# Adjacency-weighted attention over normalised rows with projection and residual output

A Trainium2 kernel in raw Bass, and a series of changes to it. Each change is traced through the code, then its result is given.

The kernel walks 32 row blocks of 128 rows against 8 key groups of 512 keys, which makes 256 steps in passes of 16; `run` unrolls the first passes, loops over the middle with `Fori` and unrolls the end. TensorE forms scores and value sums as three-term products of fp16 high and low halves, VectorE applies the shift, the adjacency tile and the row maximum, ScalarE makes high halves and exponentials, and GpSimd computes row scales and mixes. From pass 2 on, steps 6 to 9 of a pass use a Strassen-like scheme whose factors, four of them built by `make_factor` in `XF`, the sync engine stores in the DRAM tensor `kt` and later reloads into four ring slots laid over key groups 6 and 7 of `Kbuf`. Every engine runs the same `step` schedule with lags, and hand-placed semaphores order all buffers.

## The inputs

The reference program's inputs, by name, type and shape:

~~~text
x: float32 [4096, 512]
adj: float32 [4096, 4096]
L0_gnn_key: float32 [4096, 512]
L0_gnn_value: float32 [4096, 512]
L0_gnn_Wq: float32 [512, 512]
L0_gnn_bq: float32 [512]
L0_gnn_Wk: float32 [512, 512]
L0_gnn_bk: float32 [512]
L0_gnn_Wv: float32 [512, 512]
L0_gnn_bv: float32 [512]
L0_gnn_Wm: float32 [512, 512]
L0_gnn_bm: float32 [512]
~~~

## The kernel

This version passes the check below. Parts that the changes do not touch are left out, as marked.

~~~python
import concourse.bass as bass
from concourse import mybir
from contextlib import ExitStack
def adjacency_attention(nc, x, adj, key, value, Wq, bq, Wk, bk, Wv, bv, Wm, bm, out):
    fp32 = mybir.dt.float32
    fp16 = mybir.dt.float16
    bf16 = mybir.dt.bfloat16
    i32 = mybir.dt.int32
    ALU = mybir.AluOpType
    ACT = mybir.ActivationFunctionType
    X = mybir.AxisListType.X
    ABSMAX = bass.bass_isa.ReduceOp.absmax
    P = 128
    N, D = x.shape
    M = key.shape[0]
    ND = D // P
    CW = 512
    CM = CW // P
    NC = M // CW
    NB = N // P
    STEPS = NB * NC
    PASS = 2 * NC
    NPASS = STEPS // PASS
    LAG_P = 9
    LAG_V = 11
    NPAIR = NC // 2
    ADJ_SLOTS = 2
    EPS = 1e-5
    ROOT = float(N) ** 0.5
    TOP = 8192.0
    TOPQ = TOP / 2
    PSCALE = 16384.0
    EXPONENT = 0x7F800000
    assert ROOT == 64.0 and NC == 8 and N % (2 * P) == 0 and M % CW == 0 and D == 4 * P
    ctx = ExitStack()
    with ctx:
        def sb(name, shape, dt=fp32):
            return ctx.enter_context(nc.sbuf_tensor(name, shape, dt))
        def sem(name):
            return ctx.enter_context(nc.semaphore(name))
# ... lines 41 to 57 left out
        EARLY = {"bqc": ND, "bkc": ND, "bvc": ND, "ksum": NC, "vsum": NC + 2, "wmax": 5, "wpart": 2 * ND, "bdot": ND + 1}
        SMALL = {"ast": 7, "vb": 8, "bn": 6, "mv": 2, "rstd": 3, "qst": 6, "qfirst": 6, "rsum": 3}
# ... lines 60 to 63 left out
        def small_of(name, table, kept):
            at = sum(list(table.values())[:list(table).index(name)]) + (P if kept is early else 0)
            return kept[:, at:at + table[name]]
# ... lines 67 to 70 left out
        FACTORS = ["B11", "B21", "B22", "T1", "T2", "T3", "T4"]
        kt = nc.dram_tensor("key_factors", [len(FACTORS), P, 4 * CW], fp16, kind="Internal")
# ... lines 73 to 81 left out
        def bank(name):
            return ctx.enter_context(nc.psum_tensor(name, [P, 512], fp32))
        S = [bank("S0"), bank("S1")]
        R = ctx.enter_context(nc.psum_tensor("R", [P, 4, 512], fp32))
        W, O, M0 = [R[:, 0, :], bank("W1")], [R[:, 1, :], R[:, 2, :]], R[:, 3, :]
        M1 = bank("M1")
        z0, z1 = Zbuf[:, 0, :], Zbuf[:, 1, :]
        def weight(z, at):
            return z[:, at:at + ND * D].rearrange("p (k d) -> p k d", k=ND)
        Wq_sb, Wk_sb = weight(z0, 0), weight(z0, ND * D)
# ... lines 92 to 99 left out
        FIRST_KEYS, ADJ_TURN = 2, 5
        FILLS = ["A"] * ND
# ... lines 102 to 104 left out
        RING = [W[0], O[0], O[1], M0]
        ROUND = {0: [W[0], O[0], O[1], S[0]], 1: [W[0], O[0], O[1], S[0]], 2: [W[0], O[0], O[1], S[1]]}
        B_BANKS = [M1, W[0], O[1], M0]
        def bank_of(n):
            if FILLS[n] == "B":
                return B_BANKS[n - FILLS.index("B")]
            return ROUND.get(n // ND, RING)[n % ND]
        def pair_of_banks(n):
            h = 1 if FILLS[n] == "B" else n % ND // 2
            return R[:, 2 * h:2 * h + 2, :].rearrange("p b n -> p (b n)")
        def last_in_bank(n):
            return max((k for k in range(n) if bank_of(k) is bank_of(n)), default=None)
        def read_by_act(n):
            return FILLS[n] == "Wm^T"
        def reads(n, by_act):
            return sum(read_by_act(k) == by_act for k in range(n + 1))
        def last_fill(what):
            return max(n for n, f in enumerate(FILLS) if f == what)
        V_SQUARES = [0, 0, 0, 1, 2, 3, 4, 6, 10]
        V_TILES = [0] * 10 + [4 * n for n in range(1, 9)]
# ... lines 125 to 130 left out
        HS = 512.0
        def k_stage(g):
            return Kbuf[:, g * 2048:(g + 1) * 2048].rearrange("p (j d) -> p j d", j=CM)
        def k_pair(g, half, s, n=1):
            at = (g * 2 + half) * ND * CW + s * CW
            return Kbuf[:, :].bitcast(fp16)[:, at:at + n * CW]
        V_PARTS = [(g * CM, CM) for g in range(NC - 1)] + [(M // P - 4, 2), (M // P - 2, 1), (M // P - 1, 1)]
        WM_STEP, SUM_STEP, BIAS_STEP, B_STEPS, B_OUT = 6, 7, 10, {7: 0, 8: 1, 9: 2, 10: 3}, (10, 11)
        VB_LARGEST, VB_SCALES = 8, 9
        V_LOADS = [(2,), (3,), (4, 5), (6, 7, 8, 9)]
        def v_stage(j, n=1):
            if j >= M // P - 2:
                return (xr, osb)[j - (M // P - 2)][:, :]
            return Vbuf[:, (j + 2) * D:(j + 2 + n) * D]
        def v_pair(j, half):
            at = (2 * j + half) * D
            return Vbuf[:, :].bitcast(fp16)[:, at:at + D]
        FIRST_ORDER, SECOND_ORDER = [0, 1, 2, 3, 4, 5, 7, 6], [6, 7, 0, 1, 2, 3, 4, 5]
        ONE, TWO = 7, 6
        def group_at(i, j):
            if isinstance(i, int) and i + j // PASS <= 0:
                return j % NC
            return (FIRST_ORDER if j % PASS < NC else SECOND_ORDER)[j % NC]
        def tile_of(i, j):
            g = group_at(i, j)
            return Zbuf[:, j // NC % 2, g * CW:(g + 1) * CW]
        def ring(q, h, s):
            at = (NC - 2) * 2 * ND * CW + (q * 4 + h * 2 + s) * CW
            return Kbuf[:, :].bitcast(fp16)[:, at:at + CW]
        def ring_slot(q):
            at = (NC - 2) * 2 * ND * CW + q * 4 * CW
            return Kbuf[:, :].bitcast(fp16)[:, at:at + 4 * CW]
        SUM_U, SUM_W = Zbuf[:, 1, ONE * CW:(ONE + 1) * CW], Zbuf[:, 1, TWO * CW:(TWO + 1) * CW]
        FULL_1, FULL_2 = Zbuf[:, 1, TWO * CW:(TWO + 1) * CW], Zbuf[:, 1, ONE * CW:(ONE + 1) * CW]
        mixes = Zbuf[:, 0, (NC - 2) * CW:NC * CW]
        qS = Zbuf[:, 1, 0:2 * CW].bitcast(fp16).rearrange("p (h s n) -> p h s n", h=2, s=2 * ND)
        UNIT = NC - 2
        XF = W[0]
        CHAIN = {"T1": 3, "T2": 2, "T4": 2, "T3": 3}
        PIECES = [(t, s) for s in range(2) for t in CHAIN]
        def chain_before(m):
            return sum(CHAIN[t] for t, _ in PIECES[:m])
        def top_bank(what):
            return {"A": W[1], "VB": O[0]}.get(what, M1)
        def blk(ap, s):
            return ap[:, s * P:(s + 1) * P]
# ... lines 177 to 252 left out
        Q_SMALL = 5
        TOPS = {"A": 1, "K0": 2, "K1": 3, "K2": 4, "K3": 5, "VB": 6}
        KPAIRS = {"K0": (0, 1), "K1": (1, 2), "K2": (2, 3), "K3": (3, 4)}
        def wait(eng, s, v):
            if not (isinstance(v, int) and v <= 0):
                eng.wait_ge(s, v)
        class Step:
            def __init__(self, i, j):
# ... lines 261 to 266 left out
                self.has_max = t >= 1 and (not late or t - 1 < STEPS)
                self.has_P = t >= LAG_P and (not late or t - LAG_P < STEPS)
                self.has_V = t >= LAG_V and (not late or t - LAG_V < STEPS)
                self.i = i
                if fixed and self.t < NC:
                    self.pb, self.pc = 1, self.t - 1
                elif fixed and self.t < NC + 5:
                    self.pb, self.pc = 2, self.t - NC
                elif self.c >= 5:
                    self.pb, self.pc = self.b + 2, self.c - 5
                else:
                    self.pb, self.pc = self.b + 1, self.c + 3
                self.n = self.pb + 1
                self.has_prep = not late or self.pb < NB
                self.has_next = not late or b + 1 < NB
# ... lines 282 to 289 left out
                self.splits_q = self.pc == 4
                self.g = group_at(i, j)
                self.in_slot = NC * (j // NC) + self.g if fixed and i == 1 else j
                self.strassen = self.has_scores and (not fixed or i >= 2)
                self.unit = j - UNIT if self.strassen and UNIT <= j < UNIT + 4 else None
                self.unit_before = 3 * (i - 2)
                self.making = j if fixed and i == 1 else j - PASS if fixed and i == 0 else None
                self.adj_n = (PASS // ADJ_SLOTS) * i + j // ADJ_SLOTS
        def by_pool(j):
            return j % 4 == 3 and j > 3
        def in_pairs(eng, j):
            n = sum(by_pool(k) == by_pool(j) for k in range(j + 1))
            eng.wait_ge(v_ready2 if by_pool(j) else v_ready, n)
        LAST = LAG_V + 5
        SECOND_ROW = 9
        def second(s):
            u = s.j - LAG_P
            return u % 2 == 1 and not (isinstance(s.t, int) and s.t - LAG_P < SECOND_ROW)
        def spare(u):
            return isinstance(u, int) and u >= STEPS - NC and u // 2 % 2 == 0
        def spares(u):
            return sum(spare(k) for k in range(u % 2, u, 2)) if isinstance(u, int) else 0
        def slot_of(u, turn):
            if spare(u):
                return adjb[:, turn, :].bitcast(fp16).rearrange("p (h m n) -> p h m n", h=2, m=CM)
            return pT[:, turn, :, :, :]
        def landed(eng, u, turn, before):
            if spare(u):
                wait(eng, pT_spare[turn], 16 * (spares(u) + before))
            else:
                wait(eng, pT_in[turn], 16 * (u // 2 - spares(u) + before))
        def last_out(s):
            return isinstance(s.t, int) and s.b - 2 == NB - 1
        def rows_p(s):
            if spare(s.t - LAG_P):
                return qT[:, (s.j - LAG_P) % 2, :, :, :].rearrange("p h s n -> p h (s n)")
            return osb[:, :].bitcast(fp16).rearrange("p (h n) -> p h n", h=2) if second(s) else ph[:, :, :]
        FIRST = 2
        def run(engine, step):
            for i in range(FIRST):
                for j in range(PASS):
                    step(Step(i, j))
            with engine.Fori(FIRST, NPASS - 1) as i:
                for j in range(PASS):
                    step(Step(i, j))
            for j in range(PASS):
                step(Step(NPASS - 1, j))
            for j in range(LAST):
                step(Step(NPASS, j))
        block = ctx.enter_context(nc.Block())
        @block.sync
        def _(sp):
            def load_adj(b, c, slot):
                sp.dma_start(adjb[:, slot, :], adj[bass.ds(b * P, P), c * CW:(c + 1) * CW])\
                    .then_inc(adj_in[slot], 16)
# ... lines 345 to 351 left out
            for g in range(NC):
                if g == ADJ_TURN:
                    for t in range(ADJ_SLOTS):
                        load_adj(0, t, t)
                sp.dma_start(k_stage(g), kv[g, :, :, :]).then_inc(k_in[g], 16)
            def load_factor(what, q):
                sp.dma_start(ring_slot(q), kt[FACTORS.index(what), :, :]).then_inc(kr_in[q], 16)
            def load_values(parts):
                for g in parts:
                    j, m = V_PARTS[g]
                    sp.dma_start(v_stage(j, m).rearrange("p (j d) -> p j d", j=m), vv[:, j:j + m, :]).then_inc(v_in[g], 16)
            sp.dma_start(Wm_sb, Wm.rearrange("(k p) d -> p k d", p=P)).then_inc(m_in, 16)
            sp.dma_start(Wv_sb, Wv.rearrange("(p k) d -> p k d", k=ND)).then_inc(wv_in, 16)
            load_values([0, 1])
            sp.wait_ge(dot_done, 1)
            sp.dma_start(xq[:, :], x[P:2 * P, :]).then_inc(x_in, 16)
            sp.dma_start(obias[:, :], bm.partition_broadcast(P)).then_inc(bm_in, 16)
            def step(s):
                if s.unit == 0:
                    wait(sp, unit_mm, s.unit_before + 1)
                    load_factor("B22", 0)
                    wait(sp, unit_mm, s.unit_before + 2)
                    load_factor("T3", 1)
                if s.unit == 1:
                    wait(sp, scores_done, s.t)
                    load_factor("T4", 2)
                if s.has_scores and s.more_adj:
                    wait(sp, z1_ready, s.t + 1)
                    sp.sem_inc(slot_seen, 1)
                    load_adj(s.b + (s.c + ADJ_SLOTS) // NC, group_at(s.i, s.j + ADJ_SLOTS), s.j % ADJ_SLOTS)
                rows = row[:, :, :].rearrange("p h d -> p (h d)")
                if s.pc == 2 and s.has_prep:
                    wait(sp, h_split, s.n - 1)
                    sp.sem_inc(split_seen, 1)
                    wait(sp, outp_done, s.n - 4)
                    sp.sem_inc(slot_seen, 1)
                    sp.dma_start_transpose(ho[:, :, :, :].rearrange("p h s n -> p (h s) n"), rows).then_inc(h_in, 16)
                if s.has_P:
                    u = s.j - LAG_P
                    wait(sp, p_lo, s.t - LAG_P + 1)
                    sp.sem_inc(split_seen, 1)
                    turn = s.t - LAG_P
                    if not isinstance(s.t, int) or turn < STEPS - NC:
# ... lines 395 to 401 left out
                if s.c == 4 and s.has_out and not last_out(s):
                    wait(sp, o_split, s.b - 1)
                    sp.sem_inc(split_seen, 1)
                    if s.has_next:
                        wait(sp, qp_done, s.b + 2)
                        sp.sem_inc(slot_seen, 1)
                    sp.dma_start_transpose(ho[:, :, :, :].rearrange("p h s n -> p (h s) n"), rows).then_inc(o_in, 16)
                if s.splits_q and s.has_prep:
                    wait(sp, q_split, s.n - 1)
                    sp.sem_inc(split_seen, 1)
                    wait(sp, scores_done, NC * (s.n - 2))
                    sp.sem_inc(slot_seen, 1)
                    sp.dma_start_transpose(qT[:, 1 - s.p, :, :, :].rearrange("p h s n -> p (h s) n"), rows).then_inc(q_in, 16)
                    if s.more_x:
                        sp.dma_start(xq[:, :], x[bass.ds((s.pb + 1) * P, P), :]).then_inc(x_in, 16)
                first_out = isinstance(s.t, int) and s.b == 2
                if s.c == first_out and s.has_out:
                    o = s.b - 2
                    if first_out:
                        in_pairs(sp, M // P - 2)
                    wait(sp, stored, 16 * o)
                    sp.dma_start(xr[:, :], x[bass.ds(o * P, P), :]).then_inc(x2_in, 16)
                if isinstance(s.t, int) and s.t < len(V_LOADS):
                    load_values(V_LOADS[s.t])
                if s.making is not None:
                    if 0 <= s.making < 3:
                        factor, g, at = (("B11", ONE, 0), ("B21", ONE, 2), ("B22", TWO, 2))[s.making]
                        src = Kbuf[:, :].bitcast(fp16)[:, g * 2 * ND * CW:(g + 1) * 2 * ND * CW]\
                            .rearrange("p (h n) -> p h n", h=2)[:, :, at * CW:(at + 2) * CW]
                        sp.dma_start(kt[FACTORS.index(factor), :, :].rearrange("p (h n) -> p h n", h=2), src).then_inc(kb_stored, 16)
                    if s.making >= 0:
                        (t, part), half = PIECES[s.making // 2], s.making % 2
                        dst = kt[FACTORS.index(t), :, :].rearrange("p (h s n) -> p h s n", h=2, s=2)
                        sp.wait_ge(kt_lo, s.making + 1)
                        sp.dma_start(dst[:, :, part, half * 256:(half + 1) * 256], tb[:, :, :]).then_inc(kt_stored, 16)
                if s.strassen and s.j < 4:
                    if s.j == 0:
                        sp.wait_ge(kb_stored, 16 * 3)
                        sp.wait_ge(kt_stored, 16 * 2 * len(PIECES))
                        wait(sp, scores_done, PASS * (s.i - 1) + UNIT + 4)
                    load_factor(("B11", "T2", "B21", "T1")[s.j], s.j)
                if s.c == 7 and s.has_out:
                    o = s.b - 2
                    if last_out(s):
                        for h in range(2):
                            sp.wait_ge(res_ready, o + 1 + h)
                            sp.dma_start(out[o * P:(o + 1) * P, h * 256:(h + 1) * 256], xr[:, h * 256:(h + 1) * 256]).then_inc(stored, 16)
# ... lines 449 to 454 left out
        def _(pool):
# ... lines 456 to 460 left out
            def identity(nth):
                pool.memset(ident[:, :], 0.0).then_inc(ident_ready, 1)
                pool.wait_ge(ident_ready, 2 * nth - 1)
                pool.affine_select(out=ident[:, :], in_=ident[:, :], compare_op=ALU.not_equal, fill=1.0,
                                   base=0, pattern=[[-1, P]], channel_multiplier=1).then_inc(ident_ready, 1)
            identity(1)
            def rstd_of(n):
                wait(pool, stats_ready, n)
                nc.gpsimd.tensor_tensor(rstd[:, 0:1], mv[:, 1:2], eps[:, :], ALU.add).then_inc(var_ready, 1)
                wait(pool, var_ready, n)
                nc.gpsimd.tensor_tensor(rstd[:, 1:2], rstd[:, 0:1], mhalf[:, :], ALU.pow).then_inc(root_ready, 1)
                wait(pool, root_ready, n)
                nc.gpsimd.tensor_tensor(rstd[:, 2:3], rstd[:, 1:2], hscale[:, :], ALU.mult).then_inc(rstd_ready, 1)
# ... lines 474 to 496 left out
            def root_of(what):
                pool.wait_ge(wide_done, TOPS[what])
                nc.gpsimd.tensor_tensor(gmax[0:1, 5:6], gmax[0:1, 2:3] if what == "VB" else gmax[0:1, 6:7], half[0:1, :], ALU.pow)\
                    .then_inc(top_ready, 1)
# ... lines 501 to 518 left out
            def row_mixes(i):
                wait(pool, q_in, 16 * (2 * i + 1))
                wait(pool, p_lo, PASS * (i - 1) + NC + 2)
                for p, full in enumerate((FULL_1, FULL_2)):
                    hi, lo = [qT[:, p, h, :, :].rearrange("p s n -> p (s n)") for h in range(2)]
# ... lines 524 to 528 left out
                nc.gpsimd.tensor_tensor(s3, a11, a21, ALU.subtract)
                wait(pool, s_steps, 4 * (i - 2) + 3)
                nc.gpsimd.tensor_tensor(s2, s1, a11, ALU.subtract).then_inc(s_steps, 1)
                wait(pool, s_steps, 4 * (i - 2) + 4)
                nc.gpsimd.tensor_tensor(s4, a12, s2, ALU.subtract).then_inc(s_made, 1)
            def step(s):
                if s.pc == 0 and s.has_prep:
                    rstd_of(s.n)
                if isinstance(s.t, int):
                    if s.t == 0:
                        root_of("K2")
                    if s.t == 1:
                        first_row_units(2)
                    if s.t == 2:
                        root_of("K3")
                    if s.t == 3:
                        first_row_units(3)
                    if s.t == VB_LARGEST:
                        root_of("VB")
                if isinstance(s.t, int) and s.t == SUM_STEP:
                    pool.wait_ge(wm_seen, 1)
                    pool.wait_ge(start_act, ND)
                    pool.wait_ge(w_sum, 1)
                    for k in range(ND):
                        weighted_sum(sum_o, term_o, WmT[:, k, :], k, bvc, o_sum)
                if isinstance(s.t, int) and s.t == VB_SCALES:
                    pool.wait_ge(v_small, 4)
                    for j in filter(by_pool, range(M // P)):
                        nc.gpsimd.tensor_scalar(v_stage(j), v_stage(j), v_scale, None, ALU.mult).then_inc(v_scaled, 1)
                for half in range(2):
                    for j in v_tiles(s, half):
                        if by_pool(j):
                            pool.wait_ge(v_hi, j + 1)
                            nc.gpsimd.tensor_tensor(v_pair(j, 1), v_stage(j), v_pair(j, 0), ALU.subtract)\
                                .then_inc(v_ready2, 1)
                if isinstance(s.t, int) and s.t == STEPS - PASS:
                    pool.wait_ge(kt_stored, 16 * 2 * len(PIECES))
                    identity(2)
                if s.c == 2 and s.has_out:
                    wait(pool, x2_in, 16 * (s.b - 1))
                    if isinstance(s.t, int) and s.b == 2:
                        pool.wait_ge(bias_read, 1)
                    nc.gpsimd.tensor_tensor(xr[:, :], xr[:, :], obias[:, :], ALU.add).then_inc(xr_ready, 1)
                if s.strassen and s.j == 3:
                    row_mixes(s.i)
            run(pool, step)
        @block.tensor
        def _(pe):
            def split_product(ps, lhs, rhs, start, stop, added=False):
                nc.tensor.matmul(ps, lhs[0], rhs[0], start=start, stop=False, skip_group_check=added)
                nc.tensor.matmul(ps, lhs[0], rhs[1], start=False, stop=False, skip_group_check=added)
                return nc.tensor.matmul(ps, lhs[1], rhs[0], start=False, stop=stop, skip_group_check=added)
            def transpose_x(n):
                wait(pe, xs_ready, n)
                wait(pe, q_ready, n - 1)
                for s in range(ND):
                    last = nc.tensor.transpose(blk(M0, s), blk(xq, s), ident[:, :])
                last.then_inc(xT_done, 1)
            def project_q(n, out_before):
                if isinstance(n, int) and n == 1:
                    pe.wait_ge(hT_ready, 1)
                else:
                    wait(pe, h_in, 16 * (n - 1))
                wait(pe, res_ready, out_before)
                for s in range(ND):
# ... lines 594 to 596 left out
            def transpose_q():
                pe.wait_ge(q_scaled, 1)
                for s in range(ND):
                    last = nc.tensor.transpose(blk(M0, s), blk(qrow, s), ident[:, :])
                last.then_inc(qTp_done, 1)
            def flat_max(what, part, cols):
                pe.wait_ge(part_max, TOPS[what])
                if what == "VB":
                    pe.wait_ge(start_dve, reads(last_fill(NC - 1), False))
                M1 = top_bank(what)
                for c in range(cols):
# ... lines 608 to 627 left out
            def filled(last):
                nonlocal fill
                last.then_inc(start_mm, 1)
                fill += 1
# ... lines 632 to 637 left out
            def product_b(k):
                if k == 0:
                    pe.wait_ge(start_act, ND)
                    pe.wait_ge(wv_in, 16)
                    pe.wait_ge(start_dve, reads(last_fill(NC - 1), False))
                for s in range(ND):
                    last = nc.tensor.matmul(bank_of(fill + s)[:, :], Wv_sb[:, k, s * P:(s + 1) * P], WmT[:, k, :],
# ... lines 645 to 649 left out
            def skip_fill():
                nonlocal fill
                fill += 1
            def transpose_wm():
                pe.wait_ge(m_in, 16)
                wmv = Wm_sb.rearrange("f s (e k) -> f s k e", k=ND)
                for k in range(ND):
# ... lines 657 to 659 left out
                    filled(last)
            def sum_over_partitions(ps, part):
                return nc.tensor.matmul(ps, ones.to_broadcast([P, P]), part, start=True, stop=True)
            def out_bias():
# ... lines 664 to 674 left out
            def unread(n):
                for _ in range(n):
                    nc.tensor.matmul(S[1][:, 0:P], ident[:, :], ident[:, :], start=True, stop=True)
# ... lines 678 to 711 left out
            transpose_q()
            spread_max("K1")
            transpose_key(1)
            pe.wait_ge(w_sum, 1)
            pe.wait_ge(aside_read, 2)
            sum_over_partitions(wrow[:, :], sum_w).then_inc(aside_mm, 1)
            def unit_product(ps, lhs, q, start):
                for f in range(2):
                    last = split_product(ps[:, :], [lhs[:, h, f, :] for h in range(2)], [ring(q, h, f) for h in range(2)],
                                         start and f == 0, f == 1, added=not start)
                return last
            def step(s):
                if s.has_scores:
                    if s.c == 0:
                        if isinstance(s.t, int) and s.t == 0:
                            pe.wait_ge(q_ready, 1)
                        wait(pe, q_in, 16 * s.b)
                    if isinstance(s.t, int) and s.t < NC:
                        pe.wait_ge(start_dve, reads(last_fill(s.t), False))
                    if s.unit is None:
                        wait(pe, z1_ready, s.t - 1)
# ... lines 733 to 736 left out
                    elif s.unit == 0:
                        wait(pe, z1_ready, s.t - 1)
                        wait(pe, kr_in[0], 32 * (s.i - 2) + 16)
                        unit_product(S[s.j % 2], qT[:, 0, :, 0:2, :], 0, True).then_inc(unit_mm, 1)
                        wait(pe, kr_in[1], 32 * (s.i - 2) + 16)
                        wait(pe, s_ready, s.i - 1)
                        unit_product(W[0], qS[:, :, 2:4, :], 1, True).then_inc(unit_mm, 1)
                        wait(pe, kr_in[2], 32 * (s.i - 2) + 16)
                        wait(pe, p1_ready, s.i - 1)
                        unit_product(S[s.j % 2], qT[:, 0, :, 2:4, :], 2, False).then_inc(scores_done, 1)
                    elif s.unit == 1:
                        wait(pe, z1_ready, s.t - 1)
                        wait(pe, kr_in[3], 16 * (s.i - 1))
                        unit_product(S[s.j % 2], qS[:, :, 0:2, :], 3, True).then_inc(unit_mm, 1)
                    elif s.unit == 2:
                        wait(pe, kr_in[1], 32 * (s.i - 1))
                        unit_product(W[0], qS[:, :, 4:6, :], 1, True).then_inc(scores_done, 1)
                    else:
                        wait(pe, z1_ready, s.t)
                        wait(pe, kr_in[2], 32 * (s.i - 1))
                        unit_product(W[0], qT[:, 1, :, 2:4, :], 2, False).then_inc(scores_done, 1)
                if isinstance(s.t, int):
                    if s.t == 0:
# ... lines 760 to 778 left out
                if s.has_V:
# ... lines 780 to 784 left out
                    if jw % NC == 0:
                        wait(pe, o_split, s.b - 2)
                        if isinstance(s.t, int) and s.t < LAG_V + PASS:
                            pe.wait_ge(bias_read, 1)
                            if s.t > LAG_V:
                                pe.wait_ge(start_dve, reads(len(FILLS) - 1, False))
                    if isinstance(s.t, int) and s.t < LAG_V + NC:
                        for m in range(CM):
                            in_pairs(pe, (s.t - LAG_V) * CM + m)
                    for m in range(CM):
                        if s.unit == 1 and m == CM - 1:
                            wait(pe, mixed, 2 * (s.i - 1))
                            wait(pe, kr_in[0], 32 * (s.i - 1))
                            unit_product(S[s.j % 2], qS[:, :, 6:8, :], 0, False).then_inc(scores_done, 1)
                        tile = group_at(s.i, jw) * CM + m
                        last = split_product(O[(jw // NC) % 2][:, :], [slot_of(s.t - LAG_V, jw % 2)[:, h, m, :] for h in range(2)],
# ... lines 801 to 803 left out
                if s.pc == 3 and s.has_prep:
                    if isinstance(s.t, int) and s.t < NC:
                        pe.wait_ge(k_small, 4 * NPAIR)
                    elif isinstance(s.t, int) and s.t < PASS:
                        pe.wait_ge(start_dve, reads(FILLS.index("B"), False))
                    project_q(s.n, s.n - 4)
                if s.c == 3 and s.has_out and last_out(s):
# ... lines 811 to 816 left out
                if s.c == 6 and s.has_out and last_out(s):
                    for h, ps in enumerate((M1, O[1 - s.p])):
                        pe.wait_ge(res_ready, s.b - 2)
                        for f in range(ND):
                            if h == 0 and f % 2 == 0:
                                pe.wait_ge(last_lo, f // 2 + 1)
                            last = split_product(ps[:, 0:256], [ho[:, k, f, :] for k in range(2)],
                                                 [B_sb[:, k, f, h * 256:(h + 1) * 256] for k in range(2)], f == 0, f == ND - 1)
                        last.then_inc(outp_done, 1)
                if s.c == 6 and s.has_out and not last_out(s):
                    wait(pe, o_in, 16 * (s.b - 1))
# ... lines 828 to 839 left out
            def h_T(n, out_before):
                wait(act, xT_done, n)
                wait(act, outp_done, out_before)
                nc.scalar.activation(ho[:, 0, :, :].rearrange("p s n -> p (s n)"), M0[:, :], ACT.Copy).then_inc(h_hi, 1)
            def q_high(n, p):
                wait(act, qTp_done, n)
                nc.scalar.activation(qT[:, p, 0, :, :].rearrange("p s n -> p (s n)"), M0[:, :], ACT.Copy).then_inc(q_hi, 1)
# ... lines 847 to 852 left out
            def high_of_pair(dst, scale):
                nonlocal fill
                nc.scalar.activation(dst, pair_of_banks(fill), ACT.Copy, scale=scale).then_inc(start_hi, 2)
                fill += 2
# ... lines 857 to 888 left out
            def high_b_of(k):
                nonlocal fill
                nc.scalar.activation(B_sb[:, 0, k, :], bank_of(fill)[:, :], ACT.Copy, scale=b_scale).then_inc(start_hi, 1)
                fill += 1
# ... lines 893 to 1008 left out
        def _(dve):
            def row_stats(n):
                wait(dve, x_in, 16 * n)
                nc.vector.bn_stats(bn[:, :], xq[:, :]).then_inc(bn_ready, 1)
            def mean_var():
                nc.vector.bn_aggr(mv[:, :], bn[:, :]).then_inc(stats_ready, 1)
            def normalise(n):
                wait(dve, stats_ready, n)
                nc.vector.tensor_scalar(xq[:, :], xq[:, :], mv[:, 0:1], 0.0, ALU.subtract, ALU.max).then_inc(xn_ready, 1)
            def row_dot(n, qst=qst):
                nc.vector.tensor_tensor_reduce(out=xq[:, :], in0=xq[:, :], in1=wrow[:, :], scale=1.0, scalar=0.0, op0=ALU.mult,
                                               op1=ALU.add, accum_out=qst[:, 4:5]).then_inc(dot_done, 1)
# ... lines 1021 to 1040 left out
            def row_mix(n, scale, qst=qst):
                wait(dve, dot_done, n)
                nc.vector.tensor_scalar(qst[:, 5:6], qst[:, 4:5], scale, qk, ALU.mult, ALU.add).then_inc(mix_ready, 1)
# ... lines 1044 to 1058 left out
            def q_low(n, p):
                wait(dve, q_hi, n)
                nc.vector.tensor_tensor(qT[:, p, 1, :, :].rearrange("p s n -> p (s n)"), M0[:, :],
                                        qT[:, p, 0, :, :].rearrange("p s n -> p (s n)"), ALU.subtract).then_inc(q_ready, 1)
# ... lines 1063 to 1094 left out
            def largest_keys(what, a, b):
                nc.vector.tensor_reduce(kst[:, 6, a:b], ksum[:, 2 * a:2 * b].rearrange("p (a b) -> p a b", b=2), X, ALU.max)\
                    .then_inc(part_max, 1)
# ... lines 1098 to 1118 left out
            def low_of_pair(high, low, scale):
# ... lines 1120 to 1123 left out
                fill += 2
            def largest(at, weights):
                for n, w in enumerate(weights):
                    last = nc.vector.tensor_reduce(wmax[:, at + n:at + n + 1], w.rearrange("p k d -> p (k d)"), X,
                                                   ALU.max, apply_absolute_value=True)
                return last
            def widest_product(what, cols):
                widest(what, cols).then_inc(wide_done, 1)
                dve.wait_ge(wide_done, TOPS[what])
                nc.vector.tensor_tensor(gmax[0:1, 4:5], gmax[0:1, 0:1], gmax[0:1, 1:2], ALU.mult).then_inc(top_ready, 1)
            dve.wait_ge(bcol_mm, 1)
            nc.vector.tensor_copy(early[:, P:P + 3 * ND].rearrange("p (b k) -> p k b", b=3),
                                  M0[:, 0:3 * ND].rearrange("p (k b) -> p k b", b=3)).then_inc(bcol, 1)
            dve.wait_ge(bcol, 1)
            nc.vector.tensor_tensor(bdot[:, 0:ND], bqc, bkc, ALU.mult).then_inc(bdot_ready, 1)
            dve.wait_ge(bdot_ready, 1)
            nc.vector.tensor_reduce(bdot[:, ND:ND + 1], bdot[:, 0:ND], X, ALU.add).then_inc(bdot_ready, 1)
            for k in range(ND):
# ... lines 1142 to 1187 left out
            def skip_wm():
                nonlocal fill
                fill += ND
            def add_bias():
                dve.wait_ge(bm_in, 16)
                dve.wait_ge(bias_mm, 1)
                nc.vector.tensor_tensor(obias[:, :], O[0][:, :], obias[:, :], ALU.add).then_inc(bias_read, 1)
# ... lines 1195 to 1199 left out
            def make_factor(m):
                t, f = PIECES[m]
                b11, b12, b21, b22 = [[k_pair(g, h, f + at) for h in range(2)] for at in (0, 2) for g in (ONE, TWO)]
                terms = {"T1": [(b12[0], b11[0], ALU.subtract), (None, b12[1], ALU.add), (None, b11[1], ALU.subtract)],
                         "T2": [(b22[0], None, ALU.subtract), (None, b22[1], ALU.add)],
                         "T4": [(b21[0], None, ALU.subtract), (None, b21[1], ALU.add)],
                         "T3": [(b22[0], b12[0], ALU.subtract), (None, b22[1], ALU.add), (None, b12[1], ALU.subtract)]}
                wait(dve, kt_lo, 2 * m)
                for k, (first, second, op) in enumerate(terms[t]):
                    wait(dve, x_step, chain_before(m) + k)
                    nc.vector.tensor_tensor(XF[:, :], XF[:, :] if first is None else first,
                                            XF[:, :] if second is None else second, op).then_inc(x_step, 1)
            def tile_max(s):
                if s.has_max:
                    if not s.has_scores:
                        wait(dve, drop_ready, s.t)
                    q, c = (s.j - 1) // NC % 2, group_at(s.i, s.j - 1)
                    last = tile_of(s.i, s.j - 1)
                    nc.vector.tensor_tensor_reduce(out=last, in0=drop[:, :], in1=last, scale=1.0, scalar=-3.4e38,
                                                   op0=ALU.add, op1=ALU.max, accum_out=cmx[:, q, c:c + 1])\
                        .then_inc(cmax_ready, 1)
                    if s.c == 0:
                        wait(dve, cmax_ready, s.t)
                        nc.vector.tensor_reduce(smx[:, q, 0:NPAIR], cmx[:, q, :].rearrange("p (a b) -> p a b", b=2), X, ALU.max)\
                            .then_inc(rowmax_ready, 1)
                        wait(dve, exp_done, NPAIR * (s.b - 2))
                        nc.vector.tensor_copy(smx[:, q, NPAIR:2 * NPAIR], unit[:, q, :]).then_inc(smax_ready, 1)
                        wait(dve, rowmax_ready, 3 * s.b - 2)
                        nc.vector.tensor_tensor(smx[:, q, 0:NPAIR], smx[:, q, 0:NPAIR], unit[:, q, :], ALU.mult).then_inc(rowmax_ready, 1)
                        wait(dve, rowmax_ready, 3 * s.b - 1)
                        nc.vector.tensor_reduce(smx[:, q, 2 * NPAIR:2 * NPAIR + 1], smx[:, q, 0:NPAIR], X, ALU.max).then_inc(rowmax_ready, 1)
                        wait(dve, rowmax_ready, 3 * s.b)
                        nc.vector.tensor_scalar(smx[:, q, 2 * NPAIR + 1:2 * NPAIR + 2], smx[:, q, 2 * NPAIR:2 * NPAIR + 1], -1.0, None,
                                                ALU.mult).then_inc(smax_ready, 1)
            def step(s):
                r = s.p
                z = tile_of(s.i, s.j)
                if s.unit == 0:
                    wait(dve, p1_ready, s.i - 1)
                    wait(dve, unit_mm, s.unit_before + 2)
                    nc.vector.tensor_tensor(SUM_U, W[0][:, :], SUM_U, ALU.add).then_inc(mixed, 1)
                if s.unit == 1:
                    wait(dve, unit_mm, s.unit_before + 3)
                    wait(dve, drop_ready, s.t)
                    wait(dve, mixed, 2 * (s.i - 2) + 1)
                    nc.vector.tensor_tensor(SUM_W, S[s.j % 2][:, :], SUM_U, ALU.add).then_inc(mixed, 1)
                    tile_max(s)
                if s.has_scores:
                    if isinstance(s.t, int) and s.t < NC:
                        dve.wait_ge(first_units, 2 * (s.c // 2 + 1))
# ... lines 1250 to 1257 left out
                    wait(dve, adj_in[s.j % ADJ_SLOTS], 16 * (s.adj_n + 1))
                    wait(dve, p_lo, s.t - PASS - s.j + s.in_slot + 1)
                    wait(dve, drop_ready, s.t)
                    shift = rs[:, r, 3, s.g // 2:s.g // 2 + 1]
                    if not s.unit:
# ... lines 1263 to 1265 left out
                    else:
                        bank, other = ((S[s.j % 2], SUM_U), (W[0], SUM_W), (W[0], SUM_U))[s.unit - 1]
                        wait(dve, mixed, 2 * (s.i - 1))
                        nc.vector.scalar_tensor_tensor(out=z, in0=bank[:, :], scalar=shift, in1=other,
                                                       op0=ALU.add, op1=ALU.add).then_inc(y_ready, 1)
                        wait(dve, y_ready, s.unit_before + s.unit)
                        nc.vector.tensor_tensor(z, z, adjb[:, s.j % ADJ_SLOTS, :], ALU.mult).then_inc(z1_ready, 1)
                if s.unit != 1:
                    tile_max(s)
                if isinstance(s.t, int):
# ... lines 1276 to 1281 left out
                    if s.t == VB_LARGEST:
                        dve.wait_ge(v_sum, len(V_PARTS))
                        nc.vector.tensor_reduce(wmax[:, 4:5], vsum[:, :], X, ALU.max).then_inc(part_max, 1)
                if s.pc == 0 and s.has_prep:
# ... lines 1286 to 1295 left out
                if s.making is not None and s.making >= 0:
                    dve.wait_ge(kt_hi, s.making + 1)
                    half = s.making % 2
                    nc.vector.tensor_tensor(tb[:, 1, :], XF[:, half * 256:(half + 1) * 256], tb[:, 0, :], ALU.subtract).then_inc(kt_lo, 1)
                if isinstance(s.t, int) and s.t < NC - FIRST_KEYS:
                    key_low(s.t + FIRST_KEYS)
# ... lines 1302 to 1310 left out
                if s.has_scores:
# ... lines 1312 to 1314 left out
                    nc.vector.tensor_scalar(drop[:, :], drop[:, :], rs[:, r, 1, s.g // 2:s.g // 2 + 1], rs[:, r, 2, s.g // 2:s.g // 2 + 1], ALU.is_lt, ALU.mult)\
                        .then_inc(drop_ready, 1)
                if isinstance(s.t, int) and s.t == B_OUT[0]:
                    for k in range(2):
# ... lines 1319 to 1335 left out
                    if s.t == VB_LARGEST:
                        widest_product("VB", 3)
                if s.pc == 0 and s.has_prep:
                    mean_var()
                if s.pc == 1 and s.has_prep:
                    normalise(s.n)
                if s.making is not None and s.making % 2 == 1 and -1 <= s.making < 2 * len(PIECES) - 2:
                    make_factor((s.making + 1) // 2)
                if s.c == 3 and s.has_out:
                    o, q = s.b - 2, s.p
                    wait(dve, exp_done, NPAIR * (o + 1))
                    nc.vector.tensor_reduce(rsum[:, 0:1], psums[:, q, :], X, ALU.add).then_inc(rsum_ready, 1)
                    wait(dve, rsum_ready, 3 * o + 1)
# ... lines 1349 to 1366 left out
                if s.pc == 1 and s.has_prep:
                    wait(dve, h_hi, s.n)
                    wait(dve, rstd_ready, s.n)
                    nc.vector.scalar_tensor_tensor(out=row[:, 1, :], in0=xq[:, :], scalar=rstd[:, 2:3], in1=row[:, 0, :],
                                                   op0=ALU.mult, op1=ALU.subtract).then_inc(h_split, 1)
                if s.pc == 2 and s.has_prep:
                    wait(dve, h_split, s.n - 1)
                    row_dot(s.n)
                if s.pc == 3 and s.has_prep:
# ... lines 1376 to 1378 left out
                if s.splits_q and s.has_prep:
                    wait(dve, q_hi, s.n)
                    nc.vector.tensor_tensor(row[:, 1, :], xq[:, :], row[:, 0, :], ALU.subtract).then_inc(q_split, 1)
                if s.c == 6 and s.has_out:
                    wait(dve, outp_done, s.b - 1)
                    wait(dve, xr_ready, s.b - 1)
                    if isinstance(s.t, int):
                        dve.wait_ge(ounit_ready, 1)
                    if last_out(s):
                        for h, ps in enumerate((M1, O[1 - s.p])):
                            dve.wait_ge(outp_done, NB + h)
                            cols = slice(h * 256, (h + 1) * 256)
                            nc.vector.scalar_tensor_tensor(out=xr[:, cols], in0=ps[:, 0:256], scalar=ounit[:, :], in1=xr[:, cols],
# ... lines 1392 to 1396 left out
_INS = ["x", "adj", "L0_gnn_key", "L0_gnn_value", "L0_gnn_Wq", "L0_gnn_bq", "L0_gnn_Wk", "L0_gnn_bk",
        "L0_gnn_Wv", "L0_gnn_bv", "L0_gnn_Wm", "L0_gnn_bm"]
_OUTS = [((4096, 512), "float32")]
def kernel(**inputs):
# ... lines 1401 to 1406 left out
    for name in _INS:
        a = _np.ascontiguousarray(inputs[name])
        arrays[f"in_{name}_dram"] = a
        args.append(nc.dram_tensor(f"in_{name}_dram", a.shape, _mybir.dt.from_np(a.dtype), kind="ExternalInput").ap())
    for i, (shape, dtype) in enumerate(_OUTS):
        dt = _mybir.dt.from_np(_np.dtype(dtype))
        args.append(nc.dram_tensor(f"out_{i}_dram", shape, dt, kind="ExternalOutput").ap())
# ... lines 1414 to 1417 left out
~~~

## The check

Each version is built for the chip and then run in the instruction-level simulator with its race detector on. The run must end, and the outputs must be finite and agree with the reference within bounds. A version can fail by a data race (a PSUM bank conflict among them), a semaphore race, a deadlock, NaN or inf, wrong values, a read of memory that it has not written, or a refusal by the build. The simulator fills memory that was never written with NaN and refuses most reads of bytes that still belong to an earlier tile.

## Change 1, to the kernel above

~~~diff
--- before.py
+++ after.py
@@ -164,7 +164,7 @@
         FULL_1, FULL_2 = Zbuf[:, 1, TWO * CW:(TWO + 1) * CW], Zbuf[:, 1, ONE * CW:(ONE + 1) * CW]
         mixes = Zbuf[:, 0, (NC - 2) * CW:NC * CW]
         qS = Zbuf[:, 1, 0:2 * CW].bitcast(fp16).rearrange("p (h s n) -> p h s n", h=2, s=2 * ND)
-        UNIT = NC - 2
+        UNIT, MAKE_STEP = NC - 2, 19
         XF = W[0]
         CHAIN = {"T1": 3, "T2": 2, "T4": 2, "T3": 3}
         PIECES = [(t, s) for s in range(2) for t in CHAIN]
@@ -270,8 +270,10 @@
                 self.i = i
                 if fixed and self.t < NC:
                     self.pb, self.pc = 1, self.t - 1
-                elif fixed and self.t < NC + 5:
+                elif fixed and self.t < 14:
                     self.pb, self.pc = 2, self.t - NC
+                elif fixed and self.t < 21:
+                    self.pb, self.pc = 3, self.t - 14
                 elif self.c >= 5:
                     self.pb, self.pc = self.b + 2, self.c - 5
                 else:
@@ -293,7 +295,7 @@
                 self.strassen = self.has_scores and (not fixed or i >= 2)
                 self.unit = j - UNIT if self.strassen and UNIT <= j < UNIT + 4 else None
                 self.unit_before = 3 * (i - 2)
-                self.making = j if fixed and i == 1 else j - PASS if fixed and i == 0 else None
+                self.making = self.t - MAKE_STEP if fixed and MAKE_STEP - 1 <= self.t < MAKE_STEP + 2 * len(PIECES) else None
                 self.adj_n = (PASS // ADJ_SLOTS) * i + j // ADJ_SLOTS
         def by_pool(j):
             return j % 4 == 3 and j > 3
@@ -324,7 +326,7 @@
             if spare(s.t - LAG_P):
                 return qT[:, (s.j - LAG_P) % 2, :, :, :].rearrange("p h s n -> p h (s n)")
             return osb[:, :].bitcast(fp16).rearrange("p (h n) -> p h n", h=2) if second(s) else ph[:, :, :]
-        FIRST = 2
+        FIRST = 3
         def run(engine, step):
             for i in range(FIRST):
                 for j in range(PASS):
@@ -356,6 +358,13 @@
                 sp.dma_start(k_stage(g), kv[g, :, :, :]).then_inc(k_in[g], 16)
             def load_factor(what, q):
                 sp.dma_start(ring_slot(q), kt[FACTORS.index(what), :, :]).then_inc(kr_in[q], 16)
+            def h_T(s):
+                wait(sp, h_split, s.n - 1)
+                sp.sem_inc(split_seen, 1)
+                wait(sp, outp_done, s.n - 4)
+                sp.sem_inc(slot_seen, 1)
+                sp.dma_start_transpose(ho[:, :, :, :].rearrange("p h s n -> p (h s) n"), row[:, :, :].rearrange("p h d -> p (h d)"))\
+                    .then_inc(h_in, 16)
             def load_values(parts):
                 for g in parts:
                     j, m = V_PARTS[g]
@@ -367,9 +376,13 @@
             sp.dma_start(xq[:, :], x[P:2 * P, :]).then_inc(x_in, 16)
             sp.dma_start(obias[:, :], bm.partition_broadcast(P)).then_inc(bm_in, 16)
             def step(s):
+                rows = row[:, :, :].rearrange("p h d -> p (h d)")
+                if s.pc == 2 and s.has_prep and not (isinstance(s.t, int) and s.t < PASS):
+                    h_T(s)
                 if s.unit == 0:
                     wait(sp, unit_mm, s.unit_before + 1)
                     load_factor("B22", 0)
+                    sp.wait_ge(kt_stored, 16 * 2 * len(PIECES))
                     wait(sp, unit_mm, s.unit_before + 2)
                     load_factor("T3", 1)
                 if s.unit == 1:
@@ -424,8 +437,8 @@
                 if isinstance(s.t, int) and s.t < len(V_LOADS):
                     load_values(V_LOADS[s.t])
                 if s.making is not None:
-                    if 0 <= s.making < 3:
-                        factor, g, at = (("B11", ONE, 0), ("B21", ONE, 2), ("B22", TWO, 2))[s.making]
+                    if s.making in (1, 3, 5):
+                        factor, g, at = (("B11", ONE, 0), ("B21", ONE, 2), ("B22", TWO, 2))[s.making // 2]
                         src = Kbuf[:, :].bitcast(fp16)[:, g * 2 * ND * CW:(g + 1) * 2 * ND * CW]\
                             .rearrange("p (h n) -> p h n", h=2)[:, :, at * CW:(at + 2) * CW]
                         sp.dma_start(kt[FACTORS.index(factor), :, :].rearrange("p (h n) -> p h n", h=2), src).then_inc(kb_stored, 16)
@@ -437,9 +450,15 @@
                 if s.strassen and s.j < 4:
                     if s.j == 0:
                         sp.wait_ge(kb_stored, 16 * 3)
-                        sp.wait_ge(kt_stored, 16 * 2 * len(PIECES))
+                        sp.wait_ge(x_step, chain_before(7))
                         wait(sp, scores_done, PASS * (s.i - 1) + UNIT + 4)
-                    load_factor(("B11", "T2", "B21", "T1")[s.j], s.j)
+                    if s.j == 1:
+                        sp.wait_ge(kt_stored, 16 * 10)
+                    if s.j == 2:
+                        sp.wait_ge(x_step, chain_before(8))
+                    if s.j == 3:
+                        sp.wait_ge(kt_stored, 16 * 12)
+                    load_factor(("B21", "T1", "B11", "T2")[s.j], (2, 3, 0, 1)[s.j])
                 if s.c == 7 and s.has_out:
                     o = s.b - 2
                     if last_out(s):
@@ -532,7 +551,7 @@
                 wait(pool, s_steps, 4 * (i - 2) + 4)
                 nc.gpsimd.tensor_tensor(s4, a12, s2, ALU.subtract).then_inc(s_made, 1)
             def step(s):
-                if s.pc == 0 and s.has_prep:
+                if s.pc == 0 and s.has_prep and isinstance(s.t, int) and s.t < NC:
                     rstd_of(s.n)
                 if isinstance(s.t, int):
                     if s.t == 0:
@@ -561,6 +580,8 @@
                             pool.wait_ge(v_hi, j + 1)
                             nc.gpsimd.tensor_tensor(v_pair(j, 1), v_stage(j), v_pair(j, 0), ALU.subtract)\
                                 .then_inc(v_ready2, 1)
+                if s.pc == 0 and s.has_prep and not (isinstance(s.t, int) and s.t < NC):
+                    rstd_of(s.n)
                 if isinstance(s.t, int) and s.t == STEPS - PASS:
                     pool.wait_ge(kt_stored, 16 * 2 * len(PIECES))
                     identity(2)
@@ -1339,7 +1360,7 @@
                     mean_var()
                 if s.pc == 1 and s.has_prep:
                     normalise(s.n)
-                if s.making is not None and s.making % 2 == 1 and -1 <= s.making < 2 * len(PIECES) - 2:
+                if s.making is not None and s.making % 2 == 1 and s.making < 2 * len(PIECES) - 2:
                     make_factor((s.making + 1) // 2)
                 if s.c == 3 and s.has_out:
                     o, q = s.b - 2, s.p
~~~

The change starts factor making at step 18 through `MAKE_STEP`, raises `FIRST` to 3, reschedules row preparation, adds an `h_T` helper, moves later `rstd_of` calls and reorders the factor loads. Two things are to be checked: whether each row block adds 16 to `h_in` exactly once, as `project_q` counts, and whether ring slots are reloaded only after `make_factor` has read the keys beneath them.

In the new schedule a fixed step from 14 to 20 has `pb` 3 and `pc` equal to `t - 14`, so step 16 has `pc` 2 and `n` 4. Steps 3 and 10 transposed blocks 2 and 3 once each, leaving `h_in` at 32. Step 16 is not below `PASS`, so the top of the sync `step` calls `h_T(s)`, which writes all of `ho` and raises `h_in` to 48.

The old block `if s.pc == 2 and s.has_prep:` still stands lower in the same step. It repeats `h_split` ≥ 3, already passed, and `outp_done` ≥ 0, which `wait` skips. It then starts a second transpose into `ho` with nothing that waits for 48. Two DMAs write `ho` unordered, and `h_in` ends at 64, the count `project_q(5)` expects.

Ring slots 2 and 3 lie over group `ONE`, slots 0 and 1 over `TWO`. `x_step` ≥ 17 covers pieces 0 to 6, and piece 7 reads only `TWO`, whose slots wait for 20. That place holds; the double write of `ho` does not.

Verdict: it fails with a data race.

Result: the version failed with a data race.

~~~text
RaceCondition: Single-core race (core 0)
WRITE(ho) without proper synchronization with prior op WRITE(ho) that updates h_in to 48, but this WRITE only waited on h_in >= 32. Both are SDMA packets (numbered per (queue, engine) ring, over the whole run, in the order their producers registered them): prior is packets on HWDGE queue of SP (qSPDynamicHW) engines 0,1,2,3,4,5,6,7,8,9,10,11,12,13,14,15 (#62 on engine 0); current is packets on HWDGE queue of SP (qSPDynamicHW) engines 0,1,2,3,4,5,6,7,8,9,10,11,12,13,14,15 (#64 on engine 0): the two DMAs spray these bytes over their engines differently (or the simulator does not know which engin [cut]
[cut]
~~~

## Change 2, to the kernel above

~~~diff
--- before.py
+++ after.py
@@ -1211,7 +1211,7 @@
                                             XF[:, :] if second is None else second, op).then_inc(x_step, 1)
             def tile_max(s):
                 if s.has_max:
-                    if not s.has_scores:
+                    if not s.has_scores or s.unit == 1:
                         wait(dve, drop_ready, s.t)
                     q, c = (s.j - 1) // NC % 2, group_at(s.i, s.j - 1)
                     last = tile_of(s.i, s.j - 1)
@@ -1240,7 +1240,6 @@
                     nc.vector.tensor_tensor(SUM_U, W[0][:, :], SUM_U, ALU.add).then_inc(mixed, 1)
                 if s.unit == 1:
                     wait(dve, unit_mm, s.unit_before + 3)
-                    wait(dve, drop_ready, s.t)
                     wait(dve, mixed, 2 * (s.i - 2) + 1)
                     nc.vector.tensor_tensor(SUM_W, S[s.j % 2][:, :], SUM_U, ALU.add).then_inc(mixed, 1)
                     tile_max(s)
~~~

The change moves unit 1's wait on `drop_ready` from before the `SUM_W` addition to inside `tile_max`. Two things are to be checked: whether the `SUM_W` addition touches nothing that the `drop_ready` wait had ordered, and whether `tile_max` in unit 1 still reads `drop` only after `drop_ready` has reached `s.t`.

In unit 1, `j` = 7, the addition reads `S[1]` and `SUM_U` and writes `SUM_W`. TensorE's product into `S[1]` raises `unit_mm` to `s.unit_before + 3`, and unit 0's addition into `SUM_U` raises `mixed` to `2 * (s.i - 2) + 1`. Both waits still stand ahead of the addition. `drop_ready` is raised by VectorE's `tensor_scalar` on `drop`, which is none of the three operands. The tiles that `tile_max` and the scoring code handle at `j` = 5 to 7 have `j // NC % 2` = 0, so they lie in half 0 of `Zbuf`, while `SUM_U` and `SUM_W` lie in half 1. The addition loses no ordering it needs.

`drop_ready` rises once per scoring step, so a count of `s.t` means that `drop` of step `t - 1` is written. In unit 1 the condition `not s.has_scores or s.unit == 1` is true, so `wait(dve, drop_ready, s.t)` runs inside `tile_max`, ahead of the reduce with `in0=drop[:, :]`. The later `if s.unit != 1:` keeps `tile_max` to one call per step. The read stays ordered.

Verdict: it passes the check.

Result: the version passed the check.

## Change 3, to the kernel above

~~~diff
--- before.py
+++ after.py
@@ -424,8 +424,8 @@
                 if isinstance(s.t, int) and s.t < len(V_LOADS):
                     load_values(V_LOADS[s.t])
                 if s.making is not None:
-                    if 0 <= s.making < 3:
-                        factor, g, at = (("B11", ONE, 0), ("B21", ONE, 2), ("B22", TWO, 2))[s.making]
+                    if s.making in (1, 3, 5):
+                        factor, g, at = (("B11", ONE, 0), ("B21", ONE, 2), ("B22", TWO, 2))[s.making // 2]
                         src = Kbuf[:, :].bitcast(fp16)[:, g * 2 * ND * CW:(g + 1) * 2 * ND * CW]\
                             .rearrange("p (h n) -> p h n", h=2)[:, :, at * CW:(at + 2) * CW]
                         sp.dma_start(kt[FACTORS.index(factor), :, :].rearrange("p (h n) -> p h n", h=2), src).then_inc(kb_stored, 16)
@@ -437,9 +437,15 @@
                 if s.strassen and s.j < 4:
                     if s.j == 0:
                         sp.wait_ge(kb_stored, 16 * 3)
-                        sp.wait_ge(kt_stored, 16 * 2 * len(PIECES))
+                        sp.wait_ge(x_step, chain_before(7))
                         wait(sp, scores_done, PASS * (s.i - 1) + UNIT + 4)
-                    load_factor(("B11", "T2", "B21", "T1")[s.j], s.j)
+                    if s.j == 1:
+                        sp.wait_ge(kt_stored, 16 * 10)
+                    if s.j == 2:
+                        sp.wait_ge(x_step, chain_before(8))
+                    if s.j == 3:
+                        sp.wait_ge(kt_stored, 16 * 12)
+                    load_factor(("B21", "T1", "B11", "T2")[s.j], (2, 3, 0, 1)[s.j])
                 if s.c == 7 and s.has_out:
                     o = s.b - 2
                     if last_out(s):
~~~

The change spreads the three B-factor stores over makings 1, 3 and 5, reorders the first four factor loads, and replaces the full `kt_stored` wait with partial `x_step` and `kt_stored` waits. Two things are to be checked: whether the `T3` and `T4` loads follow completion of their last stores into `kt`, and whether each ring slot is overwritten only after `make_factor` has read the keys there.

The last stores of `T4` are makings 12 and 13, those of `T3` makings 14 and 15; the sync engine issues making 15 in step 31. `T2` is loaded into slot 1 in step 35, on the same queue, over 128 partitions and thus 16 DMA engines. The Trainium skill's DMA page says that each engine's semaphore increment lands only after every earlier write of that engine. `kr_in[1]` ≥ 16 therefore means that making 15's bytes have landed. TensorE waits for that count before the second product of unit 0, which raises `unit_mm` to `s.unit_before + 2`, and the sync engine waits for this before loading `T3`. `T4` is issued after it. Both loads follow their stores. `T1`'s last stores are makings 8 and 9, `T2`'s are 10 and 11, and their loads wait for `kt_stored` ≥ 160 and ≥ 192, the counts of ten and twelve makings; each making rewrites the one `tb` that the store before it reads, so the kernel must already let that store finish first.

Slots 2 and 3 cover group `ONE`, slots 0 and 1 cover `TWO`. Pieces 0 to 6 make `chain_before(7)` = 17 operations, and piece 7, a `T3`, reads only `b22` and `b12`, both in `TWO`. `B21` and `T1` go to slots 2 and 3 after 17; `B11` and `T2` go to 0 and 1 after `chain_before(8)` = 20. `kb_stored` ≥ 48 also precedes all four, and each slot receives the factor it held before.

Verdict: it passes the check.

Result: the version passed the check.

## Change 4, to the kernel above

~~~diff
--- before.py
+++ after.py
@@ -377,7 +377,6 @@
                     load_factor("T4", 2)
                 if s.has_scores and s.more_adj:
                     wait(sp, z1_ready, s.t + 1)
-                    sp.sem_inc(slot_seen, 1)
                     load_adj(s.b + (s.c + ADJ_SLOTS) // NC, group_at(s.i, s.j + ADJ_SLOTS), s.j % ADJ_SLOTS)
                 rows = row[:, :, :].rearrange("p h d -> p (h d)")
                 if s.pc == 2 and s.has_prep:
~~~

The change removes the `slot_seen` increment that stood between the `z1_ready` wait and the adjacency load on the sync queue. Two things are to be checked: whether the `z1_ready` wait alone keeps `load_adj` from overwriting an `adjb` slot before its readers finish, and whether no wait elsewhere depends on the `slot_seen` count that this increment raised.

In step `t` the sync engine runs `wait(sp, z1_ready, s.t + 1)` and then `load_adj` into slot `s.j % ADJ_SLOTS`, with the tile for step `t + 2`. Two slots and an even `PASS` make that the slot which step `t` reads. In the printed unit branch, VectorE's multiplication by `adjb[:, s.j % ADJ_SLOTS, :]` is itself the instruction that raises `z1_ready`. The removed `sp.sem_inc(slot_seen, 1)` is an increment and holds nothing back. The Trainium skill's DMA page states that a DMA's semaphore wait happens on the issuing sequencer before dispatch, so the load stays behind the `z1_ready` wait with no instruction between them.

The printed lines with `slot_seen` are increments by the sync engine between its own wait and its own DMA: ahead of the adjacency load and of the transposes into `ho` and `qT`. What consumes those transfers waits on the transfers' own semaphores: VectorE on `adj_in` at `16 * (s.adj_n + 1)`, TensorE on `h_in`, `o_in` and `q_in`, and GpSimd in `row_mixes` on `q_in`. Those counts come from `.then_inc(..., 16)` on the DMAs and are unchanged, so each consumer is released as it was.

Verdict: it passes the check.

Result: the version passed the check.

## Change 5, on top of change 3

~~~diff
--- before.py
+++ after.py
@@ -164,7 +164,7 @@
         FULL_1, FULL_2 = Zbuf[:, 1, TWO * CW:(TWO + 1) * CW], Zbuf[:, 1, ONE * CW:(ONE + 1) * CW]
         mixes = Zbuf[:, 0, (NC - 2) * CW:NC * CW]
         qS = Zbuf[:, 1, 0:2 * CW].bitcast(fp16).rearrange("p (h s n) -> p h s n", h=2, s=2 * ND)
-        UNIT = NC - 2
+        UNIT, MAKE_STEP = NC - 2, 19
         XF = W[0]
         CHAIN = {"T1": 3, "T2": 2, "T4": 2, "T3": 3}
         PIECES = [(t, s) for s in range(2) for t in CHAIN]
@@ -270,8 +270,10 @@
                 self.i = i
                 if fixed and self.t < NC:
                     self.pb, self.pc = 1, self.t - 1
-                elif fixed and self.t < NC + 5:
+                elif fixed and self.t < 14:
                     self.pb, self.pc = 2, self.t - NC
+                elif fixed and self.t < 21:
+                    self.pb, self.pc = 3, self.t - 14
                 elif self.c >= 5:
                     self.pb, self.pc = self.b + 2, self.c - 5
                 else:
@@ -293,7 +295,7 @@
                 self.strassen = self.has_scores and (not fixed or i >= 2)
                 self.unit = j - UNIT if self.strassen and UNIT <= j < UNIT + 4 else None
                 self.unit_before = 3 * (i - 2)
-                self.making = j if fixed and i == 1 else j - PASS if fixed and i == 0 else None
+                self.making = self.t - MAKE_STEP if fixed and MAKE_STEP - 1 <= self.t < MAKE_STEP + 2 * len(PIECES) else None
                 self.adj_n = (PASS // ADJ_SLOTS) * i + j // ADJ_SLOTS
         def by_pool(j):
             return j % 4 == 3 and j > 3
@@ -324,7 +326,7 @@
             if spare(s.t - LAG_P):
                 return qT[:, (s.j - LAG_P) % 2, :, :, :].rearrange("p h s n -> p h (s n)")
             return osb[:, :].bitcast(fp16).rearrange("p (h n) -> p h n", h=2) if second(s) else ph[:, :, :]
-        FIRST = 2
+        FIRST = 3
         def run(engine, step):
             for i in range(FIRST):
                 for j in range(PASS):
@@ -356,6 +358,13 @@
                 sp.dma_start(k_stage(g), kv[g, :, :, :]).then_inc(k_in[g], 16)
             def load_factor(what, q):
                 sp.dma_start(ring_slot(q), kt[FACTORS.index(what), :, :]).then_inc(kr_in[q], 16)
+            def h_T(s):
+                wait(sp, h_split, s.n - 1)
+                sp.sem_inc(split_seen, 1)
+                wait(sp, outp_done, s.n - 4)
+                sp.sem_inc(slot_seen, 1)
+                sp.dma_start_transpose(ho[:, :, :, :].rearrange("p h s n -> p (h s) n"), row[:, :, :].rearrange("p h d -> p (h d)"))\
+                    .then_inc(h_in, 16)
             def load_values(parts):
                 for g in parts:
                     j, m = V_PARTS[g]
@@ -367,9 +376,13 @@
             sp.dma_start(xq[:, :], x[P:2 * P, :]).then_inc(x_in, 16)
             sp.dma_start(obias[:, :], bm.partition_broadcast(P)).then_inc(bm_in, 16)
             def step(s):
+                rows = row[:, :, :].rearrange("p h d -> p (h d)")
+                if s.pc == 2 and s.has_prep and not (isinstance(s.t, int) and s.t < PASS):
+                    h_T(s)
                 if s.unit == 0:
                     wait(sp, unit_mm, s.unit_before + 1)
                     load_factor("B22", 0)
+                    sp.wait_ge(kt_stored, 16 * 2 * len(PIECES))
                     wait(sp, unit_mm, s.unit_before + 2)
                     load_factor("T3", 1)
                 if s.unit == 1:
@@ -379,13 +392,8 @@
                     wait(sp, z1_ready, s.t + 1)
                     sp.sem_inc(slot_seen, 1)
                     load_adj(s.b + (s.c + ADJ_SLOTS) // NC, group_at(s.i, s.j + ADJ_SLOTS), s.j % ADJ_SLOTS)
-                rows = row[:, :, :].rearrange("p h d -> p (h d)")
-                if s.pc == 2 and s.has_prep:
-                    wait(sp, h_split, s.n - 1)
-                    sp.sem_inc(split_seen, 1)
-                    wait(sp, outp_done, s.n - 4)
-                    sp.sem_inc(slot_seen, 1)
-                    sp.dma_start_transpose(ho[:, :, :, :].rearrange("p h s n -> p (h s) n"), rows).then_inc(h_in, 16)
+                if s.pc == 2 and s.has_prep and isinstance(s.t, int) and s.t < PASS:
+                    h_T(s)
                 if s.has_P:
                     u = s.j - LAG_P
                     wait(sp, p_lo, s.t - LAG_P + 1)
@@ -567,6 +575,8 @@
                             pool.wait_ge(v_hi, j + 1)
                             nc.gpsimd.tensor_tensor(v_pair(j, 1), v_stage(j), v_pair(j, 0), ALU.subtract)\
                                 .then_inc(v_ready2, 1)
+                if s.pc == 0 and s.has_prep and not (isinstance(s.t, int) and s.t < NC):
+                    rstd_of(s.n)
                 if isinstance(s.t, int) and s.t == STEPS - PASS:
                     pool.wait_ge(kt_stored, 16 * 2 * len(PIECES))
                     identity(2)
@@ -1345,7 +1355,7 @@
                     mean_var()
                 if s.pc == 1 and s.has_prep:
                     normalise(s.n)
-                if s.making is not None and s.making % 2 == 1 and -1 <= s.making < 2 * len(PIECES) - 2:
+                if s.making is not None and s.making % 2 == 1 and s.making < 2 * len(PIECES) - 2:
                     make_factor((s.making + 1) // 2)
                 if s.c == 3 and s.has_out:
                     o, q = s.b - 2, s.p
~~~

The change starts factor making at step 18, raises `FIRST` to 3, reschedules row preparation, moves later ho transposes to the step's top through `h_T`, and adds a later `rstd_of` call. Two things are to be checked: whether `rstd_of` runs once per row block, so that `var_ready`, `root_ready` and `rstd_ready` count blocks, and whether `T3` and `T4` load only after `kt_stored` is complete.

In the GpSimd `step` the version it starts from already has `if s.pc == 0 and s.has_prep:` with `rstd_of(s.n)` at the top, and that line stays. The diff adds a second call lower down for every `pc` 0 step not below `NC`. Step 8 has `pb` 2, `pc` 0 and `n` 3, so both calls run there.

The first call adds into `rstd[:, 0:1]`, raises `var_ready`, and its power operation waits for `var_ready` ≥ 3 before reading that column. The second call passes `stats_ready` ≥ 3 at once and writes `rstd[:, 0:1]` again. Its power operation also waits for `var_ready` ≥ 3, a count the first call already reached, so it reads the column without waiting for the second addition. That is a race on `rstd`. The surplus count also lets VectorE's `rstd_ready` wait for block 4 pass one computation early.

For the factors, makings 0 to 15 fall in steps 19 to 34 and store 16 × 16 = 256. In step 38 the sync engine waits for `kt_stored` ≥ 256 before `T3`, and `T4` follows in step 39, so that place holds.

Verdict: it fails with a data race.

Result: the version failed with a data race.

~~~text
RaceCondition: Single-core race (core 0)
READ(small) without proper synchronization with prior op WRITE(small) which is Pool instruction #68, but this READ is only synchronized with Pool instructions through #65.
Prior Instruction I-1294 :  PL TensorTensor wait:S[stats_ready]>=3 out=[dt.float32@small_set+23:[[41, 128], [1, 1]]] in=[dt.float32@small_set+22:[[41, 128], [1, 1]], dt.float32@fixed_set+4:[[8, 128], [1, 1]]] op=AluOpType.add  update:S[var_ready]++1
Current Instruction I-1296 :  PL TensorTensor wait:S[var_ready]>=3 out=[dt.float32@small_set+24:[[41, 128], [1, 1]]] in=[dt.float32@small_set+23:[[41, 128], [1, 1]], dt.float32@fixed_set:[[8, 128], [1, 1]]] op=AluOpType.pow  update:S[root_ready]++1
~~~
